# A change to a kernel

A Trainium2 kernel in raw Bass. Each change is traced through the code before it is run; then its result is given, and at the end why.

## The inputs

From the reference program:

~~~python
kernel_name = 'mk_macaron_d1_jaxref_r8_d968ab'
_drawn_inputs = setup_inputs
def setup_inputs(seed: int=0):
    np.random.seed(seed)
    _w = jnp.asarray
    def _L0_attn_setup():
        import jax, jax.numpy as jnp
        import numpy as np
        D_MODEL = 128
        N_HEADS = 4
        N_KV_HEADS = 2
        HEAD_DIM = D_MODEL // N_HEADS
        N_REP = N_HEADS // N_KV_HEADS
        EPS_RMS = 1e-06
        EPS_NORM = 1e-12
        def _rmsnorm(x, w):
            var = jnp.mean(jnp.square(x), axis=-1, keepdims=True)
            return x * jax.lax.rsqrt(var + EPS_RMS) * w
        def _l2norm(x):
            n = jnp.sqrt(jnp.sum(jnp.square(x), axis=-1, keepdims=True))
            return x / jnp.maximum(n, EPS_NORM)
        key = jax.random.key(seed)
        ks = jax.random.split(key, 8)
        B, L = (2, 512)
        s = 0.02
        return {'x': jax.random.normal(ks[0], (B, L, D_MODEL), dtype=jnp.float32), 'norm_w': jnp.ones((D_MODEL,), dtype=jnp.float32), 'Wq': jax.random.normal(ks[1], (D_MODEL, N_HEADS * HEAD_DIM), dtype=jnp.float32) * s, 'Wk': jax.random.normal(ks[2], (D_MODEL, N_KV_HEADS * HEAD_DIM), dtype=jnp.float32) * s, 'Wv': jax.random.normal(ks[3], (D_MODEL, N_KV_HEADS * HEAD_DIM), dtype=jnp.float32) * s, 'Wo': jax.random.normal(ks[4], (N_HEADS * HEAD_DIM, D_MODEL), dtype=jnp.float32) * s, 'gate': jnp.asarray(0.1, dtype=jnp.float32), 'log_temperature': jnp.asarray(np.log(10.0), dtype=jnp.float32)}
    _L0_attn_in = _L0_attn_setup()
    def _L0_ffn_setup():
        import jax, jax.numpy as jnp
        import numpy as np
        DIM = 128
        HIDDEN = 384
        SCALE = 1.0 / 127.0
        def _dequant(w_int, dtype):
            return w_int.astype(dtype) * jnp.asarray(SCALE, dtype)
        key = jax.random.key(seed)
        k_x, k_g, k_u, k_d = jax.random.split(key, 4)
        x = jax.random.normal(k_x, (4, 256, DIM), dtype=jnp.float32)
        w_gate = jax.random.randint(k_g, (HIDDEN, DIM), -127, 128, dtype=jnp.int32)
        w_up = jax.random.randint(k_u, (HIDDEN, DIM), -127, 128, dtype=jnp.int32)
        w_down = jax.random.randint(k_d, (DIM, HIDDEN), -127, 128, dtype=jnp.int32)
        return {'x': x, 'w_gate': w_gate, 'w_up': w_up, 'w_down': w_down}
    _L0_ffn_in = _L0_ffn_setup()
    _d = {'L0_attn_x': _L0_attn_in['x'], 'L0_attn_norm_w': _L0_attn_in['norm_w'], 'L0_attn_Wq': _L0_attn_in['Wq'], 'L0_attn_Wk': _L0_attn_in['Wk'], 'L0_attn_Wv': _L0_attn_in['Wv'], 'L0_attn_Wo': _L0_attn_in['Wo'], 'L0_attn_gate': _L0_attn_in['gate'], 'L0_attn_log_temperature': _L0_attn_in['log_temperature'], 'L0_ffn_w_gate': _L0_ffn_in['w_gate'], 'L0_ffn_w_up': _L0_ffn_in['w_up'], 'L0_ffn_w_down': _L0_ffn_in['w_down']}
    _x0 = _d['L0_attn_x']
    _d['L0_attn_x'] = jax.random.normal(jax.random.fold_in(jax.random.key(seed), 1), (8, 1024, 128), dtype=_x0.dtype)
    del _x0
    return _d
def setup_inputs(seed=0):
    import zlib
    import numpy as np
    out = dict(_drawn_inputs(seed))
    spreads = {'L0_attn_norm_w': (1.0, 0.6)}
    factors = {'L0_attn_Wq': 64.0, 'L0_attn_Wk': 64.0, 'L0_attn_Wv': 64.0, 'L0_attn_Wo': 64.0}
    for name, (base, spread) in spreads.items():
        noise = np.random.default_rng([zlib.crc32(name.encode()), seed]).standard_normal(out[name].shape)
        drawn = base * np.exp(spread * noise) if base else spread * noise
        out[name] = jnp.asarray(drawn.astype(out[name].dtype))
    for name, factor in factors.items():
        out[name] = (out[name] * factor).astype(out[name].dtype)
    return out
~~~

## The kernel

This version passes the check below. Parts that the changes do not touch are left out, as marked.

~~~python
import concourse.bass as bass
from concourse import mybir
from contextlib import ExitStack
dt = mybir.dt
ALU = mybir.AluOpType
ACT = mybir.ActivationFunctionType
AXX = mybir.AxisListType.X
def macaron_kernel(nc, x, norm_w, wq, wk, wv, wo, gate, log_temp, w_gate, w_up, w_down, out):
    f32, f16, bf16, i32 = dt.float32, dt.float16, dt.bfloat16, dt.int32
    P = 128
    B, L, D = x.shape
    HID = w_gate.shape[0]
# ... lines 13 to 20 left out
    NC = NT // TPC
    TPB = L // P
# ... lines 23 to 30 left out
    with ctx:
        def sb(name, shape, d=f32):
            return ctx.enter_context(nc.sbuf_tensor(name, shape, d))
        def sem(name):
            return ctx.enter_context(nc.semaphore(name))
# ... lines 36 to 51 left out
        NQKV = DQ + 2 * DK
# ... lines 53 to 88 left out
        AN = [sb(f"AN{i}", [P, TPC, P]) for i in range(2)]
        AS = [sb(f"AS{i}", [P, 2, TPC, P], f16) for i in range(2)]
# ... lines 91 to 105 left out
        V = [sb(f"V{i}", [P, TPB, NQKV]) for i in range(2)]
# ... lines 107 to 126 left out
        s_xin = [sem(f"s_xin{i}") for i in range(len(loads))]
        s_w = [sem(f"s_w{i}") for i in range(3)]
        s_lt, s_gate_in = sem("s_lt"), sem("s_gate_in")
        s_low, s_wtl = sem("s_low"), sem("s_wtl")
        (s_cast, s_wo_in, s_one, s_wready, s_wprep, s_wt, s_wpe, s_kact, s_const, s_hot) = [sem("s_" + n) for n in (
            "cast", "wo_in", "one", "wready", "wprep", "wt", "wpe", "kact", "const", "hot")]
        (s_stat, s_rstd, s_xn, s_xh, s_xl, s_gate, s_up, s_silu, s_h, s_hh, s_hl, s_dn,
         s_res, s_out, s_wd) = [sem("s_" + n) for n in (
            "stat", "rstd", "xn", "xh", "xl", "gate", "up", "silu", "h", "hh", "hl", "dn",
            "res", "out", "wd")]
        (a_stat, a_rstd, a_coef, a_xn, a_y, a_xh, a_xl, a_sq, a_ss, a_inv, a_qn, a_hi, a_h2, a_lo, a_full,
         a_free, a_cp, a_s, a_exp, a_pv, a_pvc, a_rd, a_on, a_oh, a_ol, a_mx, a_last) = [sem("a_" + n) for n in (
# ... lines 139 to 145 stand in the diff
            lo, hi = w_parts[r]
            return w_bank[r].bitcast(f16).rearrange("p (j n) -> p j n", n=P)[:, 0:hi - lo, :]
        block = ctx.enter_context(nc.Block())
        def drive(eng, step, n, head, tail):
            for i in range(head):
                step(i, i)
            with eng.Fori(0, (n - head - tail) // 2) as it:
                for u in range(2):
# ... lines 154 to 162 stand in the diff
                    if 0 <= k + off < NC and (op, k + off) not in early:
                        op(k + off, c + off)
            def single(i):
                step(i, i)
                if i in after:
                    after[i]()
            if not loop:
                for i in range(-hi, NC - lo):
                    single(i)
                return
            for i in range(-hi, first):
                single(i)
            with eng.Fori(0, (last - first) // 2) as it:
                for u in range(2):
                    step(first + u, it * 2 + (first + u))
            for i in range(last, NC - lo):
                single(i)
# ... lines 180 to 186 left out
        def o_norm(e, m, first=False):
            e.wait_ge(a_pvc, 2 * m + 2)
            if not first:
                e.wait_ge(a_ol, m)
            e.reciprocal(RD[:, :], PVS[:, 1, :]).then_inc(a_rd, 1)
            e.wait_ge(a_rd, m + 1)
            e.tensor_tensor(ON[:, :], PVS[:, 0, :], RD[:, :], ALU.mult).then_inc(a_on, 1)
        def last_pv_out(e):
            e.wait_ge(a_pv, B * NG)
            e.wait_ge(a_on, 2 * B - 1)
# ... lines 197 to 202 left out
        def last_split(e):
# ... lines 204 to 207 left out
            e.tensor_tensor(OL[:, :], ON[:, :], OH[:, :], ALU.subtract).then_inc(a_ol, 1)
# ... lines 209 to 219 left out
        def o_lo(e, m):
            e.wait_ge(a_oh, m + 1)
            e.tensor_tensor(OL[:, :], ON[:, :], OH[:, :], ALU.subtract).then_inc(a_ol, 1)
# ... lines 223 to 231 left out
        def ffn_dve(e, ph, only=None, after={}, between={}):
            def stats(k, c):
                if ph == 0:
                    loaded(e, c)
                g = c + NC * ph
                if g:
                    e.wait_ge(s_stat, 2 * g)
                for t in range(TPC):
                    i = e.bn_stats(bns[:, t, :], tile(c, t))
                i.then_inc(s_stat, 1)
            def aggregate(k, c):
# ... lines 243 to 248 left out
            def moments(k, c):
                stats(k, c)
                aggregate(k, c)
            def hidden(k, c):
# ... lines 253 to 255 left out
                if k >= 2 or ph:
                    e.wait_ge(s_dn, g - 1)
                e.scalar_tensor_tensor(H[k % 2][:, :, :], SG[:, :, :], k_isilu[:, 0:1], U,
                                       ALU.mult, ALU.mult).then_inc(s_h, 1)
            def residual(k, c):
# ... lines 261 to 267 left out
            def residual_of(c, dn, lo=0, hi=TPC):
                e.wait_ge(s_dn, c + NC * ph + 1)
                x_ = tiles(c)[:, lo:hi, :]
                e.scalar_tensor_tensor(x_, dn[:, lo:hi, :], k_ffn[:, 0:1], x_, ALU.mult, ALU.add).then_inc(s_res, 1)
            def amid(k, c):
# ... lines 273 to 285 left out
            def last_wo_out(k, c):
                if ph and k == 8:
                    e.wait_ge(a_last, 1)
                    e.scalar_tensor_tensor(tiles(2 * B - 1), XP.rearrange("p (t d) -> p t d", t=TPC),
                                           k_wo[:, 0:1], tiles(2 * B - 1), ALU.mult, ALU.add)\
                        .then_inc(a_last, 1)
            def x_lo(k, c):
                e.wait_ge(s_xl, c)
                e.wait_ge(s_xh, c + 1)
# ... lines 295 to 307 stand in the diff
            def rstd(k, c, n=2):
                g = c + NC * ph
# ... lines 310 to 328 left out
            def x_hi(k, c):
                g = c + NC * ph
                e.wait_ge(s_xn, g + 1)
                e.wait_ge(d_f[k % 2], (g - k % 2) * 8)
                e.tensor_copy(XS[k % 2][:, 0, :, :], XN[k % 2][:, :, :]).then_inc(s_xh, 1)
            def x_lo(k, c):
                e.wait_ge(s_xh, c + NC * ph + 1)
                if not ph and k == 2:
                    e.wait_ge(s_xl, 2)
                e.tensor_tensor(XS[k % 2][:, 1, :, :], XN[k % 2][:, :, :], XS[k % 2][:, 0, :, :],
                                ALU.subtract).then_inc(s_xl, 1)
            def h_lo(k, c):
# ... lines 341 to 343 left out
                e.tensor_tensor(HL[k % 2][:, :], hidden_16(k), HH[k % 2][:, :], ALU.subtract)\
                    .then_inc(s_hl, 1)
            def amid(k, c):
                if k in between:
                    between[k]()
            if only is not None:
                ops = dict(rstd=rstd, rstd_first=rstd_first, x_hi=x_hi, x_lo=x_lo)
                for name, c in only:
                    ops[name](c, c)
                return
            early = [(rstd_pair, 0), (x_lo, 0), (x_lo, 1)]
# ... lines 355 to 361 stand in the diff
                if k >= 2 or ph:
                    e.wait_ge(s_xl, g - 1)
                for t in range(TPC):
                    i = e.activation(XN[k % 2][:, t, :], tile(c, t), ACT.Identity,
                                     bias=NB[:, c, t:t + 1], scale=RS[:, c, t:t + 1])
                i.then_inc(s_xn, 1)
            def x_hi(k, c):
                g = c + NC * ph
                e.wait_ge(s_xn, g + 1)
                if k >= 2 or ph:
                    e.wait_ge(d_f[k % 2], (g - k % 2) * 8)
                if ph and k == 3:
                    e.wait_ge(s_xl, g)
                e.activation(XS[k % 2][:, 0, :, :], XN[k % 2][:, :, :], ACT.Copy).then_inc(s_xh, 1)
            def silu(k, c):
# ... lines 377 to 381 left out
            def h_hi(k, c):
# ... lines 383 to 386 left out
            def amid(k, c):
                if k in between:
                    between[k]()
            if only is not None:
                ops = dict(normalise=normalise, x_hi=x_hi, silu=silu)
                for name, c in only:
                    ops[name](c, c)
                return
# ... lines 395 to 403 stand in the diff
                for j in range(NJ):
                    bank_free(j)
                    for a, (wp, xp) in enumerate(passes):
# ... lines 407 to 409 left out
            def gate_(k, c):
# ... lines 411 to 418 left out
                if ph and k == 0:
                    e.wait_ge(a_exp, 2 * NG * B)
                products(k, 0, G).then_inc(s_gate, 1)
            def up(k, c):
# ... lines 423 to 427 left out
                def sums_copied(j):
                    if ph and k == 0 and j:
                        e.wait_ge(a_pvc, 4 * B - 2 + j)
                products(k, 1, U, sums_copied).then_inc(s_up, 1)
                if ph and k == NC - 1:
                    down_of(k - 2, c - 2)
# ... lines 434 to 441 stand in the diff
                if ph and k == NC - 2:
                    e.wait_ge(a_last, 2)
                elif ph and k == NC - 1:
                    e.wait_ge(s_res, g - 1)
                elif k >= 1 or ph:
                    e.wait_ge(s_res, g)
                dn = XP.rearrange("p (t d) -> p t d", t=TPC) if ph and k == NC - 2 else DN
                if ph == 0 and k == 0:
                    e.wait_ge(s_wtl, 1)
# ... lines 451 to 460 stand in the diff
                        e.wait_ge(s_hl, g + 1)
                    elif not wp:
                        e.wait_ge(s_hh, g + 1)
                    for t, j in split:
                        o = j * CH + t * P - CUT
# ... lines 466 to 472 stand in the diff
                        e.wait_ge(a_ol, 2 * B)
                    i = project(e, XP, (k - 4,))
# ... lines 475 to 486 stand in the diff
                    i_ = e.matmul(dst[:, t * P:(t + 1) * P], o_[:, t * P:(t + 1) * P],
# ... lines 488 to 490 left out
        NG = len(groups)
# ... lines 492 to 498 stand in the diff
            return [("m", half, h, t, kb) for h in range(NH) for t in range(TPC)
                    for kb in range(half + 1)]
        def bank_uses(shift):
            def planned(us):
                return [v for u in us
                        for v in ([u] if u[0] != "rows" else row_uses(u[1]) if shift else [])]
            def uses_in(k, g):
                us = MOVED.get(g, USES.get(g, [])) if k == 0 else USES.get(g, [])
                if k == B - 1 and g >= NG - 2:
                    us = USES[10] if g == NG - 1 else []
                return planned([u for u in us if not (u[0] != "wo" and k == B - 1)
# ... lines 510 to 523 left out
            def at_batch(s, k, b, v):
                return v if k is None or isinstance(b, int) else v + (b - k) * PER[s]
            def await_full(e, k, b, u):
                n = USE[k, u][0]
                e.wait_ge(a_full, at_batch(a_full, k, b, n + 1))
                return home(n)
# ... lines 530 to 532 left out
            return uses_in, await_full, await_read, seq, USE, home
# ... lines 534 to 540 stand in the diff
                n = width(g)
                G = b * NG + g
                if k * NG + g >= 1:
                    e.wait_ge(a_exp, 2 * G + hp - 1)
                if hp == 0 and i == 0:
                    e.wait_ge((d_u if shift else d_t)[qc], b * 16 + 16)
                diag = i >= TPC * qc
                for h in range(2):
                    o = SCORES[hp][:, h, 0:n]
                    i_ = e.matmul(o, QKT[k % 2][:, i // TPC, NH + hp, i % TPC * P:(i % TPC + 1) * P],
                                  QKT[k % 2][:, qc, 2 * hp + h, CH - n:CH], start=True, stop=True)
# ... lines 552 to 576 left out
            def use(k, b, u):
# ... lines 578 to 580 left out
                if n == 0:
                    e.wait_ge(a_fac, 13)
                if 1 <= n < 4:
                    e.wait_ge(a_cp, n)
# ... lines 585 to 590 left out
                if u[0] == "qkv":
                    half = u[1]
                    e.wait_ge(d_x[half], rb * 16 + 16)
# ... lines 594 to 614 left out
            if first is not None:
                use(None, None, ("qkv",) + first)
                return
            early = [u for k, u in seq if k is None and u[0] != "qkv" and u[:2] != ("m", 1)]
            late = [u for k, u in seq if k is None and u[0] != "qkv" and u not in early]
# ... lines 620 to 625 stand in the diff
            def keep_running(n):
                for _ in range(n):
# ... lines 628 to 638 stand in the diff
                        scores(k, b, g + 1, 0)
                        scores(k, b, g + 1, 1)
                    elif k + 1 < B:
                        scores(k + 1, b + 1, 0, 0)
                        scores(k + 1, b + 1, 0, 1)
                    else:
                        head()
                    weigh(k, b, g)
# ... lines 647 to 653 stand in the diff
            drive(e, step, B, 1, 3)
        def projections_read(e, shift):
            await_read = bank_uses(shift)[2]
            for i in (1, 0):
                await_read(e, B - 1, B - 1, ("wo", i))
        def att_act(e, shift, first=None):
            _, await_full, await_read, _, _, _ = bank_uses(shift)
            def exps(k, b, g):
                n = width(g)
                G = b * NG + g
                for hp in range(2):
                    e.wait_ge(a_s, 2 * G + hp + 1)
# ... lines 666 to 669 left out
            def x_hi(m, half):
                e.wait_ge(a_xn, m + 1)
                if m is not half:
                    e.wait_ge(d_x[half], (m - half) * 8)
                e.activation(AS[half][:, 0, :, :], AN[half][:, :, :], ACT.Copy).then_inc(a_xh, 1)
# ... lines 675 to 678 left out
            def v_out(kk, m, k, b, half, c):
                src = await_full(e, k, b, ("qkv", half, c))
                t0 = half * TPC + 2 * c
                e.activation(V[kk % 2][:, t0:t0 + 2, :], src.rearrange("p (t n) -> p t n", t=2),
                             ACT.Copy).then_inc(a_cp, 1)
            def squares(kk, m, k, b, half):
                await_read(e, k, b, ("qkv", half, 1))
# ... lines 686 to 690 left out
            def stack_hi(m, half):
                e.wait_ge(a_qn, m + 1)
                if not (isinstance(m, int) and m < 2):
                    e.wait_ge((d_u if shift else d_t)[half], (m - half) * 8)
# ... lines 695 to 713 left out
            def step(k, b):
                m0 = 2 * (b + 1)
                for g in range(NG):
# ... lines 717 to 722 left out
                    elif k + 1 < B:
# ... lines 724 to 728 left out
                    if k == B - 1 and g in HEAD:
                        ffn_act(e, 1, [("normalise", HEAD[g])])
# ... lines 731 to 740 stand in the diff
                        x_hi(m0 + 2 + (g == 10), int(g == 10))
            drive(e, step, B, 1, 3)
            e.activation(warm[:, :], lt_t[:, :], ACT.Silu)
        def att_pool(e, first=None):
            def rstds(m, q):
                rstds_a(m, q)
                rstds_b(m, q)
            def rstds_a(m, q):
                e.wait_ge(a_stat, 2 * m + 2)
                if not (isinstance(m, int) and m < 4):
# ... lines 751 to 757 left out
            def rstds_b(m, q):
                e.wait_ge(a_coef, 5 * m - 7)
                e.tensor_tensor(RMS[q], RMS[q], nhalf[:, 0, :], ALU.pow).then_inc(a_rstd, 1)
                e.tensor_tensor(A1[q], rv[q], one[:, :], ALU.add).then_inc(a_coef, 1)
# ... lines 762 to 773 stand in the diff
                                ALU.subtract).then_inc(a_xl, 1)
            def stack_lo(m, half):
                e.wait_ge(a_hi, m + 1)
                qn = QN[half].rearrange("p t h d -> p h t d")
                e.tensor_tensor(ST[half][:, 0:NH, :, 2, :], qn[:, 0:NH, :, :],
                                ST[half][:, 0:NH, :, 0, :], ALU.subtract)
# ... lines 780 to 792 stand in the diff
                later = k + 2 < B
                q = 2 * (k % 2)
                if later:
                    rstds(m0 + 2, q)
                if k >= 1:
                    o_lo(e, b * 2 - 1)
                if not nxt:
                    ffn_pool(e, 1, [("rstd", 0), ("x_hi", 0), ("x_lo", 0), ("rstd", 2),
                                    ("x_hi", 1), ("x_lo", 1)])
# ... lines 802 to 813 left out
        def att_dve(e, shift, first=None):
            _, await_full, await_read, _, _, _ = bank_uses(shift)
            def stats(m, c, q):
                if isinstance(m, int) and m < 4:
                    e.wait_ge(s_res, m + 1)
                elif not (isinstance(m, int) and m < 6):
                    e.wait_ge(a_coef, 5 * m - 25)
                if not (isinstance(m, int) and m < 1):
                    e.wait_ge(a_stat, 2 * m)
                for t in range(TPC):
                    i = e.bn_stats(abns[:, t, :], tile(c, t))
                i.then_inc(a_stat, 1)
                e.wait_ge(a_stat, 2 * m + 1)
                e.memset(bridge[:, :], 0.0)
                for t in range(TPC):
                    i = e.bn_aggr(AMV[q][:, t, :], abns[:, t, :])
                i.then_inc(a_stat, 1)
            def normalise(m, c, q, part=(0, TPC)):
                if isinstance(m, int) and m < 2:
# ... lines 833 to 839 stand in the diff
                if part[1] == TPC:
                    i.then_inc(a_xn, 1)
            def add_norm(m, c, q):
                if isinstance(m, int) and m < 2:
                    e.wait_ge(a_fac, 13)
                else:
                    e.wait_ge(a_coef, 5 * m - 5)
                e.wait_ge(a_xn, m + 1)
                for t in range(TPC):
                    i = e.tensor_scalar(tile(c, t), tile(c, t), A1[q][:, t:t + 1], B1[q][:, t:t + 1],
                                        ALU.mult, ALU.subtract)
                i.then_inc(a_y, 1)
            def sums(m, half):
                e.wait_ge(a_sq, m + 1)
                e.tensor_reduce(SS[half][:, :, :], SQ[:, :, :].rearrange("p t (h d) -> p t h d", d=HD),
                                AXX, ALU.add).then_inc(a_ss, 1)
                e.wait_ge(a_ss, 2 * m + 1)
                e.tensor_scalar(SS[half][:, :, :], SS[half][:, :, :], 1.0 / (QSCALE * QSCALE), k_lim[:, 0:1],
                                ALU.mult, ALU.max).then_inc(a_ss, 1)
# ... lines 859 to 869 left out
            def norms(n, ss, lo, hi, rounds=(0, 3)):
                e.wait_ge(a_ss, ss)
                root(a_inv, n, SS2[:, lo:hi, :, :], R2[:, lo:hi, :, :], RT[:, lo:hi, :, :], rounds)
            def first_factors(part):
# ... lines 874 to 876 left out
                if part == 0:
                    e.wait_ge(a_stat, 4)
                    e.wait_ge(s_wtl, 3)
                    e.tensor_scalar(V1[:, 0, :, :], var, LN_EPS, None, ALU.add).then_inc(a_fac, 1)
                    e.wait_ge(a_fac, 1)
                    e.tensor_copy(FV[:, 0, :, :], V1[:, 0, :, :])
                    e.scalar_tensor_tensor(FV[:, 1, :, :], V1[:, 0, :, :], RMS_EPS, var, ALU.mult, ALU.add)\
                        .then_inc(a_fac, 1)
                    e.wait_ge(a_fac, 2)
# ... lines 886 to 890 left out
                e.wait_ge(a_fac, 12)
                e.tensor_copy(RF4[:, :, 0:2, :], Y)
                e.tensor_scalar(A4[:, 0:2, :], Y[:, 0, :, :], 1.0, None, ALU.add)
                e.tensor_tensor(B4[:, 0:2, :], Y[:, 0, :, :], mean, ALU.mult).then_inc(a_fac, 1)
            def unit(kk, done, m, half):
                e.wait_ge(a_inv, done)
                if not (isinstance(m, int) and m < 2):
                    e.wait_ge(a_lo, m - 1)
                t0 = half * TPC
                e.tensor_tensor(
                    QN[half][:, :, :, :],
# ... lines 902 to 907 stand in the diff
                    .then_inc(a_hi, 1)
            def stack_hi2(m, half):
                e.wait_ge(a_hi, m + 1)
                if shift and not (isinstance(m, int) and m < 2):
# ... lines 912 to 914 left out
            def rows(m, k, b, half):
                if not shift:
                    return
                for _, h, t, kb in [u[1:] for u in row_uses(half)]:
                    src = await_full(e, k, b, ("m", half, h, t, kb))
                    e.tensor_reduce(MX[:, kb, t, h:h + 1], src[:, 0:CH if kb < half else (t + 1) * P],
                                    AXX, ALU.max).then_inc(a_free, 1)
                await_read(e, k, b, ("m", half, NH - 1, TPC - 1, half))
                e.tensor_tensor(MN[:, :, :], MX[:, 0, :, :], MX[:, half, :, :], ALU.max)\
                    .then_inc(a_mx, 1)
                e.wait_ge(a_mx, 3 * m + 1)
                st = [ST[half][:, 0:NH, :, 3, i].rearrange("p h t -> p t h") for i in range(2)]
                e.tensor_scalar(st[0], MN[:, :, :], -1.0, None, ALU.mult).then_inc(a_mx, 1)
                e.wait_ge(a_mx, 3 * m + 2)
                e.scalar_tensor_tensor(st[1], MN[:, :, :], -1.0, st[0], ALU.mult, ALU.subtract)\
                    .then_inc(a_mx, 1)
            def wo_out(k, b, u, c):
                src = await_full(e, k, b, u).rearrange("p (t d) -> p t d", t=TPC)
                e.scalar_tensor_tensor(tiles(c), src, k_wo[:, 0:1], tiles(c), ALU.mult, ALU.add)\
# ... lines 934 to 971 stand in the diff
                later = k + 2 < B
                q = 2 * (k % 2)
                if later:
                    stats(m0 + 2, m0 + 2, q)
                if k >= 1:
                    o_norm(e, b * 2 - 1)
                if not nxt:
# ... lines 979 to 984 stand in the diff
                    norms(10 * b + 20, 4 * b + 8, 0, 2)
                if k >= 1:
                    wo_out(k, b, ("wo", 1), b * 2 - 1)
# ... lines 988 to 995 stand in the diff
                if k >= 1:
                    o_norm(e, b * 2)
                if later:
                    normalise(m0 + 2, m0 + 2, q)
                    normalise(m0 + 3, m0 + 3, q + 1)
                if nxt:
                    rows(m0, k, b, 0)
                if not nxt:
# ... lines 1004 to 1009 stand in the diff
                if nxt:
                    rows(m0 + 1, k, b, 1)
            drive(e, step, B, 1, 3)
            last_pv_out(e)
            wo_out(B - 1, B - 1, ("wo", 0), 2 * B - 2)
# ... lines 1015 to 1024 left out
        def turn_ffn(e, ph, c):
# ... lines 1026 to 1028 left out
                e.wait_ge(s_up, g - 1)
            e.dma_start(XT[c % 2].rearrange("p s (t n) -> p (s t) n", n=P),
# ... lines 1031 to 1037 stand in the diff
                        AS[m % 2].rearrange("p s t n -> p (s t) n"), transpose=True)\
                .then_inc(d_x[m % 2], 16)
        def turn(e, shift):
            def stack(m, heads, done):
# ... lines 1042 to 1061 left out
        def _(e):
# ... lines 1063 to 1069 left out
            for c in range(NC):
                if 2 + c < len(loads):
                    lo, hi = loads[2 + c]
# ... lines 1073 to 1080 stand in the diff
                e.dma_start(ot[:, c * TPC:(c + 1) * TPC, :], X[:, c * TPC:(c + 1) * TPC, :])\
                    .then_inc(s_out, 16)
# ... lines 1083 to 1094 left out
        def _(e):
# ... lines 1096 to 1114 left out
            ffn_pool(e, 0, [("rstd_first", 0), ("x_lo", 0), ("rstd_first", 1)])
            def down_weights():
                e.wait_ge(s_wtl, 3)
                e.tensor_tensor(WD[:, :, :], WT[:, 0, 2 * NJ:2 * NJ + NW, :],
                                WT[:, 1, 2 * NJ:2 * NJ + NW, :], ALU.add).then_inc(s_wd, 1)
# ... lines 1120 to 1129 stand in the diff
        def _(e):
            e.dma_start(normw[:, :], norm_w.rearrange("(p a) -> p a", a=1)).then_inc(s_wo_in, 16)
# ... lines 1132 to 1136 left out
            e.dma_start(gate_t[:, :], bass.AP(gate.tensor, 0, on_all)).then_inc(s_gate_in, 16)
# ... lines 1138 to 1145 left out
            def weights_out(r):
                e.wait_ge(s_wpe, 3 + r)
                lo, hi = w_parts[r]
                e.activation(w16[:, lo:hi, :], w_part(r), ACT.Copy).then_inc(s_wt, 1)
            weights_out(0)
            ffn_act(e, 0, [("normalise", 1), ("x_hi", 1)])
            weights_out(1)
            e.wait_ge(s_wready, 1)
            ffn_act(e, 0, [("silu", 0)])
            hot = is_hot(e)
# ... lines 1156 to 1164 stand in the diff
                ffn_act(e, 1, [("silu", 0)])
                ffn_act(e, 1, None, {0: lambda: ffn_act(e, 1, [("silu", 1)])})
# ... lines 1167 to 1170 left out
        def _(e):
# ... lines 1172 to 1177 left out
            def cast(lo, hi):
                return e.tensor_copy(w_flt[:, lo:hi, :], w_int[:, lo:hi, :]).then_inc(s_cast, 1)
# ... lines 1180 to 1228 left out
            def low_parts(*parts):
                for r in parts:
                    e.wait_ge(s_wpe, 3 + r)
                    lo, hi = w_parts[r]
                    e.tensor_copy(w16[:, lo:hi, :], w_part(r)).then_inc(s_wtl, 1)
            def low_parts_and_hidden():
# ... lines 1235 to 1253 left out
            def rows(*stage):
                return lambda: att_dve(e, False, stage)
            def stage(name):
                return lambda: att_dve(e, False, name)
# ... lines 1258 to 1273 stand in the diff
                ffn_dve(e, 1, [("hidden", 0)])
                last_reciprocal(e, 0)
                ffn_dve(e, 1, None, {}, {1: lambda: last_reciprocal(e, 1), 2: lambda: last_norm(e),
# ... lines 1277 to 1279 left out
        def _(e):
# ... lines 1281 to 1305 left out
            def first_projection(*part):
                def project_in():
                    e.wait_ge(s_wready, 3)
                    att_pe(e, False, part)
                return project_in
            def program(has_low):
                if has_low:
                    turn_weights((2, 3, 4))
                ffn_pe(e, 0, has_low, [("gate", 0)])
                if not has_low:
                    turn_weights((2,))
# ... lines 1317 to 1328 stand in the diff
                program(0)
            with e.Else():
# ... lines 1331 to 1351 left out
~~~

## The check

Each version is built for the chip and then run in the instruction-level simulator with its race detector on. The run must end, and the outputs must be finite and agree with the reference within bounds. A version can fail by a data race, a semaphore race, a deadlock, NaN or inf, wrong values, a read of memory that it has not written, or a refusal by the build. The simulator fills memory that was never written with NaN and refuses most reads of bytes that still belong to an earlier tile.

## Change 1, to the kernel above

~~~diff
--- before.py
+++ after.py
@@ -139,7 +139,7 @@
             "stat", "rstd", "coef", "xn", "y", "xh", "xl", "sq", "ss", "inv", "qn", "hi", "h2", "lo",
             "full", "free", "cp", "s", "exp", "pv", "pvc", "rd", "on", "oh", "ol", "mx", "last")]
         s_half, s_hl_last = sem("s_half"), sem("s_hl_last")
-        a_xh0, a_fac = sem("a_xh0"), sem("a_fac")
+        a_xh0, a_xh1, a_xl0, a_fac = [sem("a_" + n) for n in ("xh0", "xh1", "xl0", "fac")]
         d_f, d_x, d_t, d_u = [[sem(f"{n}{i}") for i in range(2)] for n in ("d_f", "d_x", "d_t", "d_u")]
         w16 = WT[:, :, :, :].rearrange("p s j n -> p (s j) n")
         def w_part(r):
@@ -154,9 +154,9 @@
                     step(head + u, it * 2 + (head + u))
             for i in range(n - tail, n):
                 step(i, i)
-        def pipeline(eng, ops, early=(), after={}, loop=False, end=0):
+        def pipeline(eng, ops, early=(), after={}, loop=False, end=0, begin=2):
             lo, hi = min(o for o, _ in ops), max(o for o, _ in ops)
-            first, last = 8 - lo, NC - hi - 2 - end
+            first, last = begin - lo, NC - hi - 2 - end
             first += (last - first) % 2
             def step(k, c):
                 for off, op in ops:
@@ -295,13 +295,13 @@
                 e.tensor_tensor(XS[k % 2][:, 1, :, :], XN[k % 2][:, :, :], XS[k % 2][:, 0, :, :],
                                 ALU.subtract).then_inc(s_xl, 1)
             if only is not None:
-                ops = dict(stats=stats, aggregate=aggregate, moments=moments, hidden=hidden, x_lo=x_lo, residual=residual)
+                ops = dict(stats=stats, aggregate=aggregate, moments=moments, hidden=hidden, x_lo=x_lo)
                 for name, c in only:
                     ops[name](c, c)
                 return
             early = [(op, c) for c in range(NE if ph else 4)
                      for op in (stats, aggregate)]
-            early += [(hidden, 0)] + [(residual, NC - 3)] * (1 - ph)
+            early += [(hidden, 0)]
             pipeline(e, [(0, hidden), (0, last_h_hi), (0, amid), (6, stats), (0, last_wo_out), (-1, residual), (6, aggregate), (0, last_h_lo)],
                      early, after)
         def ffn_pool(e, ph, only=None, after={}, between={}):
@@ -355,7 +355,7 @@
             if ph:
                 early = [(rstd_pair, c) for c in range(6)] + [(x_lo, c) for c in range(3)]
             pipeline(e, [(3, x_lo), (0, amid), (0, h_lo), (5, rstd_pair)], early, after)
-        def ffn_act(e, ph, only=None, between={}):
+        def ffn_act(e, ph, only=None, between={}, behind={}):
             def normalise(k, c):
                 g = c + NC * ph
                 e.wait_ge(s_rstd, 3 * group(g) + 3)
@@ -395,9 +395,7 @@
             early = [(normalise, 0), (normalise, 1), (x_hi, 0), (x_hi, 1), (silu, 0), (silu, 1)]
             if ph:
                 early += [(normalise, 2), (x_hi, 2)]
-            pipeline(e, [(0, silu), (3, normalise), (3, x_hi), (0, amid),
-                         (0, h_hi)],
-                     early)
+            pipeline(e, [(0, silu), (3, normalise), (3, x_hi), (0, amid), (0, h_hi)], early, behind)
         def ffn_pe(e, ph, low, only=None, after={}, banks_read=None):
             def products(k, w, out, bank_free=lambda j: None):
                 passes = [(0, 0), (0, 1)] + [(1, 0)] * low
@@ -434,8 +432,12 @@
             def down(k, c):
                 if not (ph and k == NC - 3):
                     down_of(k, c)
-            def down_of(k, c):
+            def down_tail(k, c):
+                down_of(k, c, (1,))
+            def down_of(k, c, halves=(0, 1)):
                 g = c + NC * ph
+                if not ph and k == NC - 1 and 0 in halves:
+                    halves = (0,)
                 e.wait_ge(s_h, g + 1)
                 if ph and k == 0:
                     banks_read()
@@ -451,10 +453,12 @@
                     e.wait_ge(s_wd, 1)
                 full = [(t, j) for j in range(NW) for t in range(TPC) if j * CH + t * P < CUT]
                 split = [(t, j) for j in range(NJ) for t in range(TPC) if j * CH + t * P >= CUT]
-                for n, (t, j) in enumerate(full):
+                for n, (t, j) in enumerate(full if 0 in halves else []):
                     e.matmul(dn[:, t, :], H[k % 2][:, j, t * P:(t + 1) * P], WD[:, j, :],
                              start=n == 0, stop=False, skip_group_check=True)
                 for hp, wp in [(0, 0), (0, 1)][:1 + low] + [(1, 0)]:
+                    if hp not in halves:
+                        continue
                     if hp and ph and k == NC - 1:
                         e.wait_ge(s_hl_last, 1)
                     elif hp:
@@ -466,7 +470,8 @@
                         i = e.matmul(dn[:, t, :], (HH, HL)[hp][k % 2][:, o:o + P],
                                      WT[:, wp, 2 * NJ + j, :], start=False, stop=hp == 1,
                                      skip_group_check=True)
-                i.then_inc(s_dn, 1)
+                if 1 in halves:
+                    i.then_inc(s_dn, 1)
             def last_wo(k, c):
                 if ph and 4 <= k < 8:
                     if k == 4:
@@ -475,12 +480,12 @@
                     if k == 7:
                         i.then_inc(a_last, 1)
             if only is not None:
-                ops = dict(gate=gate_, up=up)
+                ops = dict(gate=gate_, up=up, down_tail=down_tail)
                 for name, c in only:
                     ops[name](c, c)
                 return
             early = [(gate_, 0)] if ph else [(gate_, 0), (up, 0)]
-            pipeline(e, [(1, gate_), (-1, down), (0, last_wo), (1, up)], early, after, True, 0 if ph else 2)
+            pipeline(e, [(1, gate_), (-1, down), (0, last_wo), (1, up)], early, after, True, 0 if ph else 4, 8 if ph else 2)
         def project(e, dst, ts=range(TPC)):
             for t in ts:
                 for a, (o_, wp) in enumerate([(OH, 0), (OL, 0), (OH, 1)]):
@@ -492,7 +497,7 @@
         G0 = TPC
         USES = {0: [("qkv", 0, 0), ("qkv", 0, 1)], 1: [("qkv", 1, 0), ("qkv", 1, 1)],
                 3: [("wo", 1)], 8: [("rows", 0)], 10: [("wo", 0)], 11: [("rows", 1)]}
-        MOVED = {0: [], 1: [], 3: USES[0], 4: USES[1]}
+        MOVED = {0: [], 1: [], 4: USES[0], 6: USES[1]}
         FIRST = [("qkv", h, c) for h in range(2) for c in range(2)] + [("rows", 0)]
         LATE = [("rows", 1)]
         def row_uses(half):
@@ -534,7 +539,7 @@
         def width(g):
             qc, i = groups[g]
             return CH - max(0, i - TPC * qc) * P
-        def att_pe(e, shift, first=None, head=None):
+        def att_pe(e, shift, first=None, head=None, down_tail=None):
             uses_in, _, await_read, seq, USE, home = bank_uses(shift)
             def scores(k, b, g, hp):
                 qc, i = groups[g]
@@ -620,6 +625,7 @@
             e.wait_ge(a_cp, 4)
             e.wait_ge(s_h, NC)
             if shift:
+                down_tail()
                 e.wait_ge(s_res, NC)
                 for u in early:
                     use(None, None, u)
@@ -628,11 +634,12 @@
                     e.matmul(XP, ident16[:, :], WT[:, 0, 0:4, :].rearrange("p j n -> p (j n)"), start=True,
                              stop=True)
             if not shift:
-                keep_running(8)
+                keep_running(3)
             scores(0, 0, 0, 0)
             scores(0, 0, 0, 1)
             if not shift:
-                keep_running(5)
+                down_tail()
+                keep_running(3)
             def step(k, b):
                 for g in range(NG):
                     if g + 1 < NG:
@@ -647,7 +654,7 @@
                     if k == 0 and g == 0:
                         for u in late:
                             use(None, None, u)
-                    if k == 0 and g == 3:
+                    if k == 0 and g == 4:
                         e.wait_ge(s_res, NC)
                     for u in uses_in(k, g):
                         use(k, b, u)
@@ -731,10 +738,10 @@
                     if k == 0 and g == G0 - 1:
                         pv_out(0, G0, True)
                     if k + 1 < B:
-                        g_ = g - 3 if k == 0 else g
+                        g_ = {4: 0, 6: 1}.get(g) if k == 0 else g
                         if g_ in (0, 1):
                             qkv_out(k + 1, m0 + g_, k, b, g_)
-                        g_ = g - 2 if k == 0 else g
+                        g_ = g - 4 if k == 0 else g
                         if g_ in (5, 6):
                             stack_hi(m0 + (g_ == 6), int(g_ == 6))
                     if k + 2 < B and g in (9, 10):
@@ -762,12 +769,11 @@
                 e.tensor_tensor(B1[q], rv[q], AMV[q][:, :, 0], ALU.mult).then_inc(a_coef, 1)
             def first_x_hi(m, half):
                 e.wait_ge(a_xn, m + 1)
-                if m >= 2:
-                    e.wait_ge(d_x[half], 16)
-                e.tensor_copy(AS[half][:, 0, :, :], AN[half][:, :, :]).then_inc(a_xh0, 1)
+                e.wait_ge(d_x[half], 16)
+                e.tensor_copy(AS[half][:, 0, :, :], AN[half][:, :, :]).then_inc(a_xh1, 1)
             def x_lo(m, half):
                 if isinstance(m, int) and m < 4:
-                    e.wait_ge(a_xh0, m + 1)
+                    e.wait_ge(a_xh1, m - 1)
                 else:
                     e.wait_ge(a_xh, m - 3)
                 e.tensor_tensor(AS[half][:, 1, :, :], AN[half][:, :, :], AS[half][:, 0, :, :],
@@ -780,13 +786,14 @@
                 e.tensor_tensor(ST[half][:, NH:NQK, :, 1, :], qn[:, NH:NQK, :, :],
                                 ST[half][:, NH:NQK, :, 0, :], ALU.subtract).then_inc(a_lo, 1)
             if first is not None:
-                {"rstds_a": rstds_a, "rstds_b": rstds_b, "x_hi": first_x_hi, "x_lo": x_lo,
-                 "stack_lo": stack_lo}[first[0]](first[1], first[1])
+                {"rstds_a": rstds_a, "rstds_b": rstds_b, "stack_lo": stack_lo}[first[0]](first[1], first[1])
                 return
             stack_lo(1, 1)
-            for m in range(2, 4):
-                first_x_hi(m, m - 2)
-                x_lo(m, m - 2)
+            first_x_hi(2, 0)
+            x_lo(2, 0)
+            rstds(3, 3)
+            first_x_hi(3, 1)
+            x_lo(3, 1)
             def step(k, b):
                 m0 = 2 * (b + 1)
                 nxt = k + 1 < B
@@ -833,7 +840,10 @@
                     e.wait_ge(a_fac, 13)
                 else:
                     e.wait_ge(a_rstd, m - 1)
-                    e.wait_ge(a_xl, m - 1)
+                    if isinstance(m, int) and m < 4:
+                        e.wait_ge(a_xl0, m - 1)
+                    else:
+                        e.wait_ge(a_xl, m - 3)
                 for t in range(*part):
                     i = e.tensor_scalar(AN[q % 2][:, t, :], tile(c, t), AMV[q][:, t, 0:1],
                                         RMS[q][:, t:t + 1], ALU.subtract, ALU.mult)
@@ -902,6 +912,16 @@
                     V[kk % 2][:, t0:t0 + TPC, 0:DQ + DK].rearrange("p t (h d) -> p t h d", d=HD),
                     R[half][:, :, :].unsqueeze(3).to_broadcast([P, TPC, NQK, HD]), ALU.mult)\
                     .then_inc(a_qn, 1)
+            def first_split(m):
+                e.wait_ge(a_xn, m + 1)
+                e.tensor_copy(AS[m][:, 0, :, :], AN[m][:, :, :]).then_inc(a_xh0, 1)
+                e.wait_ge(a_xh0, m + 1)
+                e.tensor_tensor(AS[m][:, 1, :, :], AN[m][:, :, :], AS[m][:, 0, :, :],
+                                ALU.subtract).then_inc(a_xl0, 1)
+            def first_v_out(c):
+                src = await_full(e, None, None, ("qkv", 0, c))
+                e.tensor_copy(V[0][:, 2 * c:2 * c + 2, :], src.rearrange("p (t n) -> p t n", t=2))\
+                    .then_inc(a_cp, 1)
             def first_stack_hi(m):
                 e.wait_ge(a_qn, m + 1)
                 e.tensor_copy(ST[m][:, :, :, 0, :].rearrange("p h t d -> p t h d"), QN[m][:, :, :, :])\
@@ -934,38 +954,41 @@
                     .then_inc(a_free, 1)
             if first == "sums":
                 sums(0, 0)
-                norms(0, 2, 0, 1, (0, 2))
                 return
             if first == "unit":
-                norms(0, 2, 0, 1, (2, 3))
+                norms(0, 2, 0, 1)
                 unit(0, 10, 0, 0)
-                first_stack_hi(0)
+                return
+            if first == "stack":
                 stack_hi2(0, 0)
+                sums(1, 1)
                 return
             if first == "second":
-                sums(1, 1)
                 norms(10, 4, 1, 2)
                 unit(0, 20, 1, 1)
                 first_stack_hi(1)
                 stack_hi2(1, 1)
                 normalise(2, 2, 2)
+                stats(3, 3, 3)
                 return
             if first == "third":
-                normalise(3, 3, 3)
                 for m in range(2):
                     add_norm(m, m, m)
+                normalise(3, 3, 3)
                 return
             if first is not None:
                 what, m, *part = first
                 if what == "factors":
                     first_factors(m)
+                elif what == "split":
+                    first_split(m)
+                elif what == "v_out":
+                    first_v_out(*part)
                 else:
                     {"stats": stats, "normalise": normalise}[what](m, m, m, *part)
                 return
             for half in range(2):
                 rows(half, None, None, half)
-            for m in range(2, 4):
-                add_norm(m, m, m)
             def step(k, b):
                 m0 = (b + 1) * 2
                 nxt = k + 1 < B
@@ -979,6 +1002,8 @@
                     ffn_dve(e, 1, [("moments", c) for c in range(4)])
                 if later:
                     stats(m0 + 3, m0 + 3, q + 1)
+                if k == 0:
+                    o_norm(e, b * 2, True)
                 if nxt:
                     sums(m0, 0)
                     sums(m0 + 1, 1)
@@ -988,8 +1013,6 @@
                 if nxt:
                     unit(k + 1, 10 * b + 30, m0, 0)
                     unit(k + 1, 10 * b + 30, m0 + 1, 1)
-                if k == 0:
-                    o_norm(e, b * 2, True)
                 if nxt:
                     stack_hi2(m0, 0)
                     stack_hi2(m0 + 1, 1)
@@ -1004,6 +1027,9 @@
                     ffn_dve(e, 1, [("moments", c) for c in range(4, NE)])
                 if nxt:
                     wo_out(k, b, ("wo", 0), b * 2)
+                if k == 0:
+                    for m in range(2, 4):
+                        add_norm(m, m, m)
                 if later:
                     add_norm(m0 + 2, m0 + 2, q)
                     add_norm(m0 + 3, m0 + 3, q + 1)
@@ -1031,7 +1057,10 @@
                         XS[c % 2].rearrange("p s t n -> p (s t) n"), transpose=True)\
                 .then_inc(d_f[c % 2], 16)
         def turn_x(e, m):
-            e.wait_ge(a_xl, m + 1)
+            if m < 2:
+                e.wait_ge(a_xl0, m + 1)
+            else:
+                e.wait_ge(a_xl, m - 1)
             if m >= 2:
                 e.wait_ge(a_cp, 2 * m - 2)
             e.dma_start(AXT[m % 2].rearrange("p s (t n) -> p (s t) n", n=P),
@@ -1073,8 +1102,8 @@
                     e.dma_start(X[:, lo * TPC:hi * TPC, :], xt[:, lo * TPC:hi * TPC, :])\
                         .then_inc(s_xin[2 + c], 16)
                 turn_ffn(e, 0, c)
-                if c in (13, 14):
-                    turn_x(e, c - 13)
+                if c in (12, 13):
+                    turn_x(e, c - 12)
             hot = is_hot(e)
             def store(c):
                 e.wait_ge(s_res, NC + c + 1)
@@ -1120,10 +1149,7 @@
             def first(*stages):
                 return lambda: [att_pool(e, stage) for stage in stages]
             ffn_pool(e, 0, None, {-1: down_weights,
-                                  9: first(("x_hi", 0), ("x_lo", 0)), 10: first(("x_hi", 1), ("x_lo", 1)),
-                                  11: first(("rstds_a", 2)),
-                                  15: first(("rstds_b", 3))},
-                     {13: first(("rstds_b", 2), ("rstds_a", 3)), 14: first(("stack_lo", 0))})
+                                  12: first(("rstds_a", 2)), 13: first(("stack_lo", 0)), 14: first(("rstds_b", 2))})
             att_pool(e)
             ffn_pool(e, 1)
         @block.scalar
@@ -1156,9 +1182,9 @@
             def first(*stages):
                 return lambda: [att_act(e, False, stage) for stage in stages]
             ffn_act(e, 0, None, {0: lambda: ffn_act(e, 0, [("silu", 1)]),
-                                 13: first(("v_out", 0, 0), ("v_out", 0, 1), ("squares", 0)),
-                                 14: first(("v_out", 1, 0)),
-                                 15: first(("v_out", 1, 1), ("squares", 1))})
+                                 13: first(("v_out", 1, 0)),
+                                 14: first(("stack_hi", 0), ("v_out", 1, 1), ("squares", 1))},
+                    {12: first(("squares", 0))})
             e.activation(warm[:, :], lt_t[:, :], ACT.Exp)
             e.wait_ge(s_wready, 2)
             def finish():
@@ -1258,16 +1284,20 @@
             def weights_and_rows():
                 rows("normalise", 1)()
                 weights_low()
+            def split_and_copy():
+                rows("split", 1)()
+                rows("v_out", 0, 0)()
+            def copy_and_stats():
+                rows("v_out", 0, 1)()
+                rows("stats", 2)()
             def factors_and_weights():
                 rows("factors", 1)()
                 weights_factors()
-            ffn_dve(e, 0, None, {-3: lambda: low_parts(2), -2: low_parts_and_hidden, NC - 1: stage("second")},
+            ffn_dve(e, 0, None, {-3: lambda: low_parts(2), -2: low_parts_and_hidden, 12: stage("sums"), NC - 1: stage("second")},
                     {1: weights_scaled, 2: rows("stats", 0), 3: rows("stats", 1), 4: rows("factors", 0),
                      5: factors_and_weights, 6: rows("factors", 2), 7: rows("factors", 3),
-                     8: rows("normalise", 0, (0, 2)), 9: rows("normalise", 0, (2, 4)),
-                     10: weights_and_rows, 11: rows("stats", 2), 12: rows("stats", 3),
-                     13: stage("sums"), 14: stage("unit"),
-                     15: lambda: ffn_dve(e, 0, [("residual", NC - 3)])})
+                     8: rows("normalise", 0), 9: rows("split", 0), 10: weights_and_rows,
+                     11: split_and_copy, 12: copy_and_stats, 13: stage("unit"), 14: stage("stack")})
             stage("third")()
             hot = is_hot(e)
             def finish():
@@ -1317,12 +1347,14 @@
                 ffn_pe(e, 0, has_low, [("up", 0)])
                 if not has_low:
                     turn_weights((3, 4))
-                ffn_pe(e, 0, has_low, None, {11: first_projection(0, 0), 12: first_projection(0, 1),
-                                             13: first_projection(1, 0), 14: first_projection(1, 1)})
+                ffn_pe(e, 0, has_low, None, {10: first_projection(0, 0), 11: first_projection(0, 1),
+                                             12: first_projection(1, 0), 13: first_projection(1, 1)})
                 def head():
                     ffn_pe(e, 1, has_low, [("gate", 0)])
+                def down_tail():
+                    ffn_pe(e, 0, has_low, [("down_tail", NC - 1)])
                 def attention(e_, shift):
-                    att_pe(e_, shift, None, head)
+                    att_pe(e_, shift, None, head, down_tail)
                     ffn_pe(e_, 1, has_low, None, {}, lambda: projections_read(e_, shift))
                 by_heat(e, attention, hot)
             with e.If(low < 1):
~~~

### Trace

**Step 1. The hunks in order.**
- Semaphores: `a_xh1` and `a_xl0` are added.
- `pipeline` gains `begin`; `first` becomes `begin - lo`, and PE passes 8 or 2.
- DVE FFN: the early `residual` of NC-3 is dropped.
- `ffn_act` gains `behind`.
- `down_of` gains `halves`. The last phase-0 down product splits over bank DN, with its tail run in `att_pe`.
- `MOVED` goes from {3, 4} to {4, 6}; the `s_res` wait goes from g == 3 to g == 4; `keep_running` counts shrink.
- ACT attention at k == 0: `qkv_out` at g = 4, 6; `stack_hi` by `g - 4`, formerly `g - 2`.
- Pool: in the prologue, `first_x_hi` and `x_lo` only for m = 2, 3; `rstds(3, 3)` moves in.
- DVE: `normalise` waits on `a_xl0` or `a_xl`; `first_split` and `first_v_out` are new; stages are reordered.
- DVE step: `o_norm` at k == 0 and `add_norm` of 2, 3 are moved.
- `turn_x` waits and positions c = 12, 13; new stage tables for Pool, ACT, DVE and PE.

**Step 2. Sizes.** x is (8, 1024, 128), so B = 8 and there are 64 tiles. With TPC = 4, NC = 16. `USES` reaches 11, so NG = 12.

**Step 3. Do the split semaphores count correctly?** `first_split(0)` and `first_split(1)` give `a_xl0` 1 and 2. Pool `x_lo(2)` and `x_lo(3)` wait `a_xh1` 1 and 2 and give `a_xl` 1 and 2. `normalise(2)` waits `a_xl0` >= 1 and `normalise(4)` waits `a_xl` >= 1, each being the last reader of AN[0]. `turn_x(2)` waits `a_xl` >= 1. These agree.

**Step 4. Can `a_cp`, now raised by two engines, be met by the wrong increment?** DVE copies uses 0 and 1; ACT copies 2 and 3. `if 1 <= n < 4: e.wait_ge(a_cp, n)` holds PE's third projection until both DVE copies are done, and ACT's copy awaits that projection through `await_full`. The increments are ordered.

**Step 5. And `a_hi`?** ACT raises it for m = 0, DVE for m = 1. DVE runs `stack_hi2(0, 0)`, which waits `a_hi` >= 1, in stage "stack" before `first_stack_hi(1)` in "second". Ordered. ACT's dispatch of "stack_hi" stands in left-out lines.

**Step 6. Does the prologue run through?** Sync turns m = 0 after `turn_ffn` 12, which needs `s_up` >= 11, reached at PE step 9. PE projects (0, 0) after step 10. DVE copies it at 11; PE projects (0, 1) after 11; DVE copies it at 12. ACT squares after its step 12, so the DVE "sums" after 12 is fed. DVE "unit" at 13 feeds ACT `stack_hi(0)` at 14, and Pool's `stack_lo(0)` after 13 waits for that. Nothing on ACT up to silu 14 needs Pool beyond its step 13. No cycle shows.

**Step 7. The split down product.** Half 0 issues the `full` matmuls and hp = 0; the tail issues hp = 1 with `stop` and raises `s_dn` to 16. Between them PE touches XP and SCORES. In the base, DVE could still be reading DN for the last residual while scores ran, until the `s_res` wait at g == 3. That wait now stands at g == 4, together with the moved uses. The tail needs `s_res` >= 15, which is residual 14 at DVE step 15, and that needs down 14 from PE step 15. It advances.

**Step 8. `MOVED` no longer covers g = 3 at k = 0.** `USES[3]` is `("wo", 1)`, which has no reader at k = 0. The filter's printed line ends without its closing bracket, so another condition follows in the left-out line. It cannot be read, and it carries no weight here.

**Step 9. Pool and DVE before the loop.** DVE "second" ends with `normalise(2)`, giving `a_xn` = 3, and `stats(3)`, giving `a_stat` = 8. Pool does `first_x_hi(2)`, `x_lo(2)`, then `rstds(3, 3)`, which raises `a_rstd` to 2. DVE "third" then passes `normalise(3)`, so `a_xn` = 4. These meet.

**Step 10. ACT at k = 0, group by group.** `drive(e, step, B, 1, 3)` runs `step(0, 0)` statically, with `m0` = 2. `g_ = g - 4` lies in (5, 6) at g = 9 and g = 10.
- g = 9: `stack_hi(2, 0)`, raising `a_hi` from 2 to 3.
- g = 9 again: `if k + 2 < B and g in (9, 10)` issues `x_hi(4, 0)`, which does `e.wait_ge(a_xn, m + 1)`, so `a_xn` >= 5.
- g = 10: `stack_hi(3, 1)`, raising `a_hi` to 4, then `x_hi(5, 1)`.

With the old `g - 2`, both stacks stood at g = 7 and 8, before any `x_hi`. Does anything on DVE now need the second stack before it can give `a_xn` = 5?

**Step 11. DVE at k = 0.** After the two `unit` calls come `stack_hi2(m0, 0)` and `stack_hi2(m0 + 1, 1)`. Then stand `if k >= 1: o_norm`, and `if later: normalise(m0 + 2, m0 + 2, q)`. `stack_hi2(3, 1)` begins with `e.wait_ge(a_hi, m + 1)`, so `a_hi` >= 4, before any test of `shift`. `normalise(4)`, the only source of the fifth `a_xn`, is issued after it.

The counts confirm this: `a_xn` has one increment each from m = 0 to 3, so it is 4. `a_hi` has m = 0, 1 and 2, so it is 3.

**Step 12. Does the cycle close?** ACT at g = 9 waits for `a_xn` = 5. DVE reaches `normalise(4)` only past `a_hi` = 4. That increment is ACT's `stack_hi(3, 1)` at g = 10, behind the blocked `x_hi(4)`. The Trainium skill's PSUM page states that the ScalarE and VectorE queues are strict FIFO, and each engine has one instruction stream, so neither can step over its wait. No other printed code raises `a_hi` for m = 3 or `a_xn` for m = 4. The stop is independent of timing and of `shift`.

**Step 13. The remaining move.** `add_norm(2)` and `add_norm(3)` follow `wo_out` of k = 0 on DVE, past the blocked wait. Their `a_coef` values 5 and 10 come from Pool's rstds 2 and 3. The wait guarding A1[2] against rstds 6 is left out.

**Step 14. Weighing.** The renumbered semaphores and the prologue hold as far as printed. The unseen filter and dispatch are only possible faults. The ACT and DVE cycle in batch 0 is certain on every schedule, so the forecast is that the run stops there with both engines waiting on each other.

Verdict before the run: it deadlocks (chance of passing: 4 in 100).

### Result

The version deadlocked.

~~~text
DeadlockException: Deadlock detected!
simulate(): machine quiescent with 36 timeline(s) still parked — deadlock:
  core 0 I-142: parked on SemWait { wait: SyncWait { sync_type: semaphore, id: 154, ant_name: Some("a_lo"), wait_mode: sem_ge_imm, wait_value: Some(4), wait_reg: None }, receive_overhead_ns: 0 }
  core 0 I-1452: parked on SemWait { wait: SyncWait { sync_type: semaphore, id: 144, ant_name: Some("a_xn"), wait_mode: sem_ge_imm, wait_value: Some(5), wait_reg: None }, receive_overhead_ns: 4 }
  core 0 I-4093: parked on SemWait { wait: SyncWait { sync_type: semaphore, id: 152, ant_name: Some("a_hi"), wait_mode: sem_ge_imm, wait_value: Some(4), wait_reg: None }, receive_overhead_ns: 7 }
  core 0 I-754: parked on SemWait { wait: SyncWait { sync_type: semaphore, id: 152, ant_name: Some("a_hi"), wait_mode: sem_ge_imm, wait_value: Some(4), wait_reg: None }, receive_overhead_ns: 35 }
[cut]
~~~

## Trying a fix

Steps 10 to 12 found it: `a_xn` 5 is ACT's `x_hi(4)` wait, `a_hi` 4 DVE's; `a_lo` 4 follows. The fault is `g - 4`; `g - 2` restores both stacks before `x_hi`, keeping the moved projections. `3: []` keeps step 8's readerless use out, likely already filtered.

~~~diff
--- before.py
+++ after.py
@@ -498,5 +498,5 @@
         USES = {0: [("qkv", 0, 0), ("qkv", 0, 1)], 1: [("qkv", 1, 0), ("qkv", 1, 1)],
                 3: [("wo", 1)], 8: [("rows", 0)], 10: [("wo", 0)], 11: [("rows", 1)]}
-        MOVED = {0: [], 1: [], 4: USES[0], 6: USES[1]}
+        MOVED = {0: [], 1: [], 3: [], 4: USES[0], 6: USES[1]}
         FIRST = [("qkv", h, c) for h in range(2) for c in range(2)] + [("rows", 0)]
         LATE = [("rows", 1)]
@@ -742,5 +742,5 @@
                         if g_ in (0, 1):
                             qkv_out(k + 1, m0 + g_, k, b, g_)
-                        g_ = g - 4 if k == 0 else g
+                        g_ = g - 2 if k == 0 else g
                         if g_ in (5, 6):
                             stack_hi(m0 + (g_ == 6), int(g_ == 6))
~~~

The stacks stand at g = 7 and 8, behind `qkv_out` at 6 and before `x_hi` at 9, so `a_hi` reaches 4 and DVE can give `a_xn` 5. They need the two `unit` results, fed by copies issued by g = 6 and by `o_norm`, whose sums come at g = 3. The empty entry adds no use. The moved `add_norm` calls and the split down product could still hide a race behind the deadlock, since left-out waits guard their buffers. Chance of passing: 76 in 100.

The patched version passed the check.

The run confirms that putting both stacks back ahead of `x_hi` removes the deadlock; the patched version was not run on a chip. `o_norm` gives the `unit` calls no data; it only stands ahead of them in DVE's stream, so they come after its wait for `a_pvc`. The patch cures the fault and gives up the later stack positions, one line of the change. `g - 3` would also place `stack_hi(3, 1)` ahead of `x_hi(4, 0)` within g = 9; it was not run. `3: []` rests on a guess at the left-out filter, and no run tested it alone, so its need is unproven.

## Why change 1 failed

The rule that decides the case: an in-order engine must not wait for another engine's increment while an increment that the other engine needs first stands behind that wait in its own stream. It comes from the FIFO queues of the skill page on PSUM, so a chip would hang too. Before the change, `g - 2` protected these lines: both stacks came at g = 7 and 8, before any `x_hi`.

The trace in hindsight. The forecast was right, by the real cause. Steps 10 to 12 decided it, and they hold. Step 5 rested on the left-out dispatch of "stack_hi", step 8 on the cut filter in `uses_in`, and step 13 on the left-out guard of A1[2]. The result shows that the prologue of step 6 and the split down product of step 7 let the run reach batch 0; the patched version keeps both. It also keeps the moved `add_norm` of step 13, so that doubt named no fault the check finds. It settles step 8's doubt less well, because the added `3: []` excludes that use whatever the left-out filter does.

To carry over. When calls on one in-order engine are moved to later groups, check every wait that now stands ahead of them: its producer on another engine must not itself need the moved call's increment first.
